# A change to a kernel

A Trainium2 kernel in raw Bass. Each change is traced through the code before it is run; then its result is given, and at the end why.

## The inputs

From the reference program:

~~~python
kernel_name = 'mk_vit_tower_d1_tok_img512_r4_ce720e'
~~~

The reference program's inputs, by name, type and shape:

~~~text
x: float32 [32, 3, 64, 64]
L0_tok_W: float32 [128, 768]
L0_tok_b: float32 [128]
L0_attn_L_param: float32 [128, 64]
L0_attn_P_left: float32 [128, 64, 2]
L0_attn_P_right: float32 [128, 2, 64]
L0_attn_B: float32 [128, 64]
L0_attn_C: float32 [128, 64]
L0_attn_D: float32 [128]
L0_attn_log_dt: float32 [128, 1]
L0_ffn_input_patterns: float32 [512, 128]
L0_ffn_process_input_weights: float32 [256, 512]
L0_ffn_process_values: float32 [256, 64]
L0_ffn_output_input_weights: float32 [512, 64]
L0_ffn_output_patterns: float32 [512, 128]
~~~

## The kernel

This version passes the check below. Parts that the changes do not touch are left out, as marked.

~~~python
import concourse.bass as bass
from concourse import mybir
from contextlib import ExitStack
FP32 = mybir.dt.float32
ALU = mybir.AluOpType
ACT = mybir.ActivationFunctionType
AX = mybir.AxisListType
P = 128
BATCH = 32
PATCHES = 16
TOK = BATCH * PATCHES
TILES = TOK // P
IMGS = P // PATCHES
KC = 6
STATE = 64
TAPS = PATCHES
N_IN, N_PROC, N_OUT, D_PV = 512, 256, 512, 64
K_IN, K_PROC, K_OUT = 64, 128, 64
EPS = 1e-5
GAUSS_MEAN = 0.3989
DENSITY_OUT = 0.2059
AIM_OUT, AIM_PROC = 53, 118
START_OUT = (2.95, 3.1)
STEPS_OUT = (1.0, 0.8)
STEPS_PROC = (1.0, 0.7)
TINY = 1e-30
PARTS_OUT, PARTS_PROC = 8, 4
RANKS = 24
LOW = -3.0e38
PICKED = -1.0e38
C_L, C_PL, C_PR, C_B, C_C = 0, STATE, 3 * STATE, 5 * STATE, 6 * STATE
C_D, C_DT = 7 * STATE, 7 * STATE + 1
C_TB = C_DT + 1
SSM_COLS = 7 * STATE + 3
LN1_AT = 3
class Layer:
    def __init__(self, sem, run):
        self.picked_in = sem(f"{run}_picked_in")
        self.picked_in_t = sem(f"{run}_picked_in_t")
        self.in_t = sem(f"{run}_in_t")
        self.z_proc = sem(f"{run}_z_proc")
        self.a_proc = sem(f"{run}_a_proc")
        self.top_proc = sem(f"{run}_top_proc")
        self.neg_max = sem(f"{run}_neg_max")
        self.exp_proc = sem(f"{run}_exp_proc")
        self.weights = sem(f"{run}_weights")
        self.inv_sum = sem(f"{run}_inv_sum")
        self.weights_t = sem(f"{run}_weights_t")
        self.w_t = sem(f"{run}_w_t")
        self.agg = sem(f"{run}_agg")
        self.agg_sb = sem(f"{run}_agg_sb")
        self.z_out = sem(f"{run}_z_out")
        self.a_out = sem(f"{run}_a_out")
        self.picked_out = sem(f"{run}_picked_out")
        self.picked_out_t = sem(f"{run}_picked_out_t")
        self.out_t = sem(f"{run}_out_t")
        self.y = sem(f"{run}_y")
        self.result = sem(f"{run}_result")
        self.stored = sem(f"{run}_stored")
def build(nc, x_t, w_t, ssm, ip_t, piw_t, pv, oiw_t, op, out):
    ctx = ExitStack()
    with ctx:
        def sb(name, shape, dtype=FP32):
            return ctx.enter_context(nc.sbuf_tensor(name, shape, dtype))
        def pb(name, shape):
            return ctx.enter_context(nc.psum_tensor(name, shape, FP32))
        def sem(name):
            return ctx.enter_context(nc.semaphore(name))
        xt = sb("xt", [P, KC, TOK])
        wt = sb("wt", [P, KC, P])
        par = sb("par", [P, SSM_COLS])
        ipt = sb("ipt", [P, N_IN])
        piwt = sb("piwt", [P, N_IN // P, N_PROC])
        pvs = sb("pvs", [P, N_PROC // P, D_PV])
        oiwt = sb("oiwt", [D_PV, N_OUT])
        ops = sb("ops", [P, N_OUT // P, P])
        ident = sb("ident", [P, P])
        iota = sb("iota", [P, RANKS])
        minus_half = sb("minus_half", [P, TILES])
        tiny = sb("tiny", [P, 1])
        ones_col = sb("ones_col", [P, 1])
        el = sb("el", [P, STATE])
        dt = sb("dt", [P, 1])
        hdt = sb("hdt", [P, 1])
        g = sb("g", [P, STATE])
        g_plus = sb("g_plus", [P, STATE])
        g_minus = sb("g_minus", [P, STATE])
        ig = sb("ig", [P, STATE])
        a_diag = sb("a_diag", [P, STATE])
        xu = sb("xu", [P, 2, STATE])
        yv = sb("yv", [P, 2, STATE])
        vx = sb("vx", [P, 4])
        one_minus = sb("one_minus", [P, 4])
        det = sb("det", [P, 4])
        xs = sb("xs", [P, 4, STATE])
        xh = sb("xh", [P, 2, STATE])
        xf = sb("xf", [P, 2, STATE])
        bi = sb("bi", [P, STATE])
        junk = sb("junk", [P, 6, STATE])
        wdot = sb("wdot", [P, 2])
        decayed = sb("decayed", [P, STATE])
        half_step = sb("half_step", [P, STATE])
        states = sb("states", [P, TAPS, STATE])
        cs = sb("cs", [P, TAPS, STATE])
        csum = sb("csum", [P, STATE])
        taps = sb("taps", [P, TAPS])
        tap0 = sb("tap0", [P, 1])
        tap_diag = sb("tap_diag", [P, TAPS, P])
        h_t = sb("h_t", [P, TOK])
        hsum, hsq, neg_mean, var1, rstd1, shift1 = (
            sb(name, [P, TILES]) for name in ("hsum", "hsq", "neg_mean", "var1", "rstd1", "shift1"))
        norm_junk = sb("norm_junk", [P, 2 * TILES, P])
        gelu_junk = sb("gelu_junk", [P, 1])
        stats = sb("stats", [P, TILES, 6])
        mv = sb("mv", [P, TILES, 2])
        vare = sb("vare", [P, TILES])
        rstd = sb("rstd", [P, TILES])
        xn = sb("xn", [P, TILES, P])
        xn_t = sb("xn_t", [P, TOK])
        h2_t = sb("h2_t", [P, TOK])
        xn2 = sb("xn2", [P, TILES, P])
        xn2_t = sb("xn2_t", [P, TOK])
        g1 = sb("g1", [P, TILES, N_IN])
        g2 = sb("g2", [P, TILES, N_PROC])
        g3 = sb("g3", [P, TILES, N_OUT])
# ... lines 126 to 150 left out
        after = sb("after", [P, 3 * TILES])
# ... lines 152 to 165 left out
        ps_h = pb("ps_h", [P, TOK])
        ps_c = pb("ps_c", [P, TOK])
        ps_t = [pb(f"ps_t{i}", [P, 4, P]) for i in range(2)]
        ps_z = [pb(f"ps_z{i}", [P, N_IN]) for i in range(2)]
        ps_q = [pb(f"ps_q{i}", [P, 2 * N_PROC]) for i in range(2)]
        ps_a = [ps_h, ps_c]
        s_par, s_w = sem("s_par"), sem("s_w")
        s_x = [sem(f"s_x{c}") for c in range(KC)]
        s_ip, s_piw, s_pv, s_oiw, s_op = (sem(n) for n in ("s_ip", "s_piw", "s_pv", "s_oiw", "s_op"))
        s_gelu_table = sem("s_gelu_table")
        s_zeroed, s_const = sem("s_zeroed"), sem("s_const")
        s_exp = sem("s_exp")
        s_dve = sem("s_dve")
        s_pool = sem("s_pool")
        s_state = sem("s_state")
        s_cs = sem("s_cs")
        s_tap = sem("s_tap")
        s_diag = sem("s_diag")
        s_h = sem("s_h")
        s_ht = sem("s_ht")
        s_htok = sem("s_htok")
        s_hsum, s_mean1, s_hsq, s_std1 = sem("s_hsum"), sem("s_mean1"), sem("s_hsq"), sem("s_std1")
        s_var, s_rstd = sem("s_var"), sem("s_rstd")
        s_xn, s_xnp, s_xnt = sem("s_xn"), sem("s_xnp"), sem("s_xnt")
        s_conv = sem("s_conv")
        s_h2 = sem("s_h2")
        s_h2tok = sem("s_h2tok")
        s_xn2, s_xn2p, s_xn2t = sem("s_xn2"), sem("s_xn2p"), sem("s_xn2t")
        s_z1, s_g1 = sem("s_z1"), sem("s_g1")
        s_guess = [[sem(f"s_guess{s}{n}") for n in range(3)] for s in range(3)]
        s_prepared = [[sem(f"s_prepared{s}{n}") for n in range(2)] for s in range(3)]
# ... lines 197 to 202 left out
        STEPS = (STEPS_OUT, STEPS_PROC, STEPS_OUT)
        WIDTH = (N_IN, N_PROC, N_OUT)
        PAIRS = ((0, 1), (2, 3))
        def on_dve(s, t):
            return s == 0 and t == 1
        def count_there(eng, s, n, t):
            if on_dve(s, t):
                eng.wait_ge(s_dve_count[n], 1)
            else:
                eng.wait_ge(s_count[s][n], t + 1 - (s == 0 and t > 1))
        block = ctx.enter_context(nc.Block())
        @block.sync
        def _(sp):
            sp.dma_start(par[:, :], ssm).then_inc(s_par, 16)
            for c in range(KC):
                sp.dma_start(xt[:, c, :], x_t[c]).then_inc(s_x[c], 16)
            sp.dma_start(ipt[:, :], ip_t).then_inc(s_ip, 16)
            sp.dma_start(piwt[:, :, :], piw_t).then_inc(s_piw, 16)
            sp.dma_start(pvs[:, :, :], pv).then_inc(s_pv, 16)
            sp.dma_start(oiwt[:, :], oiw_t).then_inc(s_oiw, 16)
            sp.dma_start(ops[:, :, :], op).then_inc(s_op, 16)
            def store(run):
                for n in range(2):
                    sp.wait_ge(run.result, n + 1)
                    sp.dma_start(out[:, n * 2 * P:(n + 1) * 2 * P],
                                 o_sb[:, n * 2 * P:(n + 1) * 2 * P]).then_inc(run.stored, 16)
                sp.wait_ge(run.stored, 32)
            store(fast)
            sp.wait_ge(s_redo, 1)
            with sp.If(sp.value_load(redo[0:1, 0:1]) != 0):
                store(general)
        @block.gpsimd
        def _(pool):
            G = nc.gpsimd
# ... lines 237 to 240 left out
            G.iota(iota[:, :], pattern=[[1, RANKS]], base=0, channel_multiplier=0,
                   allow_small_or_imprecise_dtypes=True).then_inc(s_const, 1)
            pool.wait_ge(s_zeroed, 1)
            G.affine_select(out=ident[:, :], in_=ident[:, :], compare_op=ALU.not_equal, fill=1.0,
                            base=0, pattern=[[-1, P]], channel_multiplier=1).then_inc(s_const, 1)
            pool.wait_ge(s_const, 5)
            def inv_std(n):
                pool.wait_ge(s_var, n + 1)
                G.tensor_tensor(rstd[:, n:n + 1], vare[:, n:n + 1], minus_half[:, 0:1],
                                ALU.pow).then_inc(s_rstd, 1)
            def norm1_mean():
                pool.wait_ge(s_hsum, TILES)
                G.tensor_scalar(neg_mean[:, :], hsum[:, :], -1.0 / P, 0.0, ALU.mult, ALU.add).then_inc(s_mean1, 1)
            def norm1_std():
                pool.wait_ge(s_hsq, TILES)
                G.tensor_scalar(var1[:, :], hsq[:, :], 1.0 / P, EPS, ALU.mult, ALU.add).then_inc(s_pool, 1)
                pool.wait_ge(s_pool, 1)
                G.tensor_tensor(rstd1[:, :], var1[:, :], minus_half[:, :], ALU.pow).then_inc(s_pool, 1)
                pool.wait_ge(s_pool, 2)
                G.tensor_tensor(shift1[:, :], neg_mean[:, :], rstd1[:, :], ALU.mult).then_inc(s_std1, 1)
            pool.wait_ge(s_par, 16)
            for k in range(TAPS):
                pool.wait_ge(s_state, k + 1)
                G.tensor_tensor(cs[:, k, :], par[:, C_C:C_C + STATE], states[:, k, :], ALU.mult).then_inc(s_cs, 1)
                if k == LN1_AT:
                    norm1_mean()
                if k == LN1_AT + 2:
                    norm1_std()
            for t in range(TILES):
                inv_std(t)
            def prepare(s, n, t):
                j = s * TILES + t
                width, density, aim = WIDTH[s], (0.3989 if s == 1 else DENSITY_OUT), (AIM_PROC if s == 1 else AIM_OUT)
                rate = STEPS[s][n] / (2.0 * width * GAUSS_MEAN * width * density)
                old = tiny[:, 0:1] if s == 1 and n == 0 else guess[:, j, n:n + 1]
                if on_dve(s, t):
                    factor, shift = 2 * rate, -2 * aim * rate
                else:
                    factor, shift = -rate, (width - 2 * aim) * rate
                G.tensor_scalar(slope[:, j, n:n + 1], gsum[:, j:j + 1], factor, 0.0,
                                ALU.mult, ALU.add).then_inc(s_prepared[s][n], 1)
                G.tensor_scalar(start[:, j, n:n + 1], gsum[:, j:j + 1], shift, old, ALU.mult, ALU.add).then_inc(s_prepared[s][n], 1)
# ... lines 283 to 308 left out
        def _(act):
            A = nc.scalar
            act.dma_start(wt[:, :, :], w_t).then_inc(s_w, 16)
            act.wait_ge(s_par, 16)
            A.activation(el[:, :], par[:, C_L:C_L + STATE], ACT.Exp).then_inc(s_exp, 1)
            A.activation(dt[:, :], par[:, C_DT:C_DT + 1], ACT.Exp).then_inc(s_exp, 1)
            def tap(k):
                act.wait_ge(s_cs, k + 1)
                A.activation(csum[:, :], cs[:, k, :], ACT.Identity, accum_out=taps[:, k:k + 1]).then_inc(s_tap, 1)
                value = taps[:, k:k + 1]
                if k == 0:
                    act.wait_ge(s_tap, 1)
                    A.activation(tap0[:, :], taps[:, 0:1], ACT.Identity,
                                 bias=par[:, C_D:C_D + 1]).then_inc(s_tap, 1)
                    value = tap0[:, :]
                act.wait_ge(s_tap, k + 2)
                A.activation(tap_diag[:, k, :], ident[:, :], ACT.Copy, scale=value).then_inc(s_diag, 1)
            act.wait_ge(s_const, 5)
            act.wait_ge(s_h, 1)
            A.activation(h_t[:, :], ps_h[:, :], ACT.Identity, bias=par[:, C_TB:C_TB + 1]).then_inc(s_ht, 1)
            for k in range(TAPS):
                tap(k)
                if k == LN1_AT:
                    act.wait_ge(s_htok, TILES)
                    for t in range(TILES):
                        A.activation(norm_junk[:, t, :], ps_t[0][:, t, :], ACT.Identity,
                                     accum_out=hsum[:, t:t + 1]).then_inc(s_hsum, 1)
                if k == LN1_AT + 1:
                    act.wait_ge(s_mean1, 1)
                    for t in range(TILES):
                        A.activation(norm_junk[:, TILES + t, :], ps_t[0][:, t, :], ACT.Square,
                                     bias=neg_mean[:, t:t + 1], accum_out=hsq[:, t:t + 1]).then_inc(s_hsq, 1)
                if k == LN1_AT + 3:
                    act.wait_ge(s_std1, 1)
                    for t in range(TILES):
                        A.activation(xn[:, t, :], ps_t[0][:, t, :], ACT.Identity, bias=shift1[:, t:t + 1],
                                     scale=rstd1[:, t:t + 1]).then_inc(s_xn, 1)
                if k == LN1_AT + 4:
                    act.wait_ge(s_xnp, TILES)
                    A.activation(xn_t[:, :], ps_t[1][:, :, :], ACT.Copy).then_inc(s_xnt, 1)
            A.activation(gelu_junk[:, :], tiny[:, :], ACT.Gelu).then_inc(s_gelu_table, 1)
            for n, pair in enumerate(PAIRS):
                act.wait_ge(s_xn2p, 2 * n + 2)
                A.activation(xn2_t[:, n * 2 * P:(n + 1) * 2 * P], ps_q[n][:, 0:2 * P], ACT.Copy).then_inc(s_xn2t, 1)
            def count(s, n, t, src):
                j = s * TILES + t
                if s == 1 and n == 0:
                    at = tiny[:, 0:1]
                else:
                    act.wait_ge(s_guess[s][n], 2 * (t + 1) if s == 1 else t + 1)
                    at = guess[:, j, n:n + 1]
                if n == 0 and t >= 2 and not on_dve(s, t - 2):
                    count_there(act, s, 2, t - 2)
                elif n == 0 and t < 2 and s:
                    count_there(act, s - 1, 2, t + 2)
                A.activation(sign_out[:, t % 2, 0:WIDTH[s]], src[:, t, :], ACT.Sign, scale=-1.0, bias=at,
                             accum_out=counted[:, j, n:n + 1]).then_inc(s_count[s][n], 1)
            def move_in(run, t):
                act.wait_ge(run.picked_in_t, t + 1)
                A.activation(rt[:, t % 2, :], ps_t[t % 2][:, :, :], ACT.Copy).then_inc(run.in_t, 1)
            def gelu_proc(run, t):
                act.wait_ge(run.z_proc, t + 1)
                j = TILES + t
                A.activation(g2[:, t, :], ps_q[t % 2][:, 0:N_PROC], ACT.Gelu,
                             accum_out=gsum[:, j:j + 1]).then_inc(run.a_proc, 1)
            def exp_proc(run, t):
                act.wait_ge(run.top_proc, t + 1)
                A.mul(neg_max[:, t:t + 1], top8[:, t, 0:1], -1.0).then_inc(run.neg_max, 1)
                act.wait_ge(run.neg_max, t + 1)
                A.activation(e2[:, t, :], g2[:, t, :], ACT.Exp, bias=neg_max[:, t:t + 1]).then_inc(run.exp_proc, 1)
            def move_weights(run, t):
                act.wait_ge(run.weights_t, t + 1)
                A.activation(rt[:, t % 2, 0:N_PROC], ps_t[t % 2][:, 0:2, :], ACT.Copy).then_inc(run.w_t, 1)
            def move_agg(run, t):
                act.wait_ge(run.agg, t + 1)
                A.activation(agg_t[:, t, :], ps_a[t % 2][0:D_PV, 0:P], ACT.Copy).then_inc(run.agg_sb, 1)
# ... lines 385 to 390 left out
            def move_out(run, t):
                act.wait_ge(run.picked_out_t, t + 1)
                A.activation(rt3[:, :, t * P:(t + 1) * P], ps_t[t % 2][:, :, :], ACT.Copy).then_inc(run.out_t, 1)
            def gelu_in(t):
                act.wait_ge(s_z1, t + 1)
                act.wait_ge(s_rstd, t + 1)
                A.activation(g1[:, t, :], ps_z[t % 2][:, :], ACT.Gelu, scale=rstd[:, t:t + 1],
                             accum_out=gsum[:, t:t + 1]).then_inc(s_g1, 1)
            gelu_in(0)
            gelu_in(1)
# ... lines 401 to 459 left out
        def _(dve):
            V = nc.vector
            steps = [0]
            def step(ins):
                ins.then_inc(s_dve, 1)
                steps[0] += 1
                return steps[0]
            def after_step(n):
                dve.wait_ge(s_dve, n)
            vr = par[:, C_PR:C_PR + 2 * STATE].rearrange("p (i n) -> p i n", i=2)
            pl = par[:, C_PL:C_PL + 2 * STATE].rearrange("p (i n) -> p i n", i=2)
            def dot(out_, u, v, j):
                return V.scalar_tensor_tensor(out=junk[:, j, :], in0=u, scalar=1.0, in1=v, op0=ALU.mult,
                                              op1=ALU.mult, accum_out=out_)
            dve.wait_ge(s_par, 16)
            dve.wait_ge(s_exp, 2)
            n = step(V.tensor_scalar(hdt[:, :], dt[:, :], 0.5, None, ALU.mult))
            after_step(n)
            n = step(V.tensor_scalar(g[:, :], el[:, :], hdt[:, 0:1], None, ALU.mult))
            after_step(n)
            n = step(V.tensor_scalar(g_plus[:, :], g[:, :], 1.0, None, ALU.add))
            step(V.tensor_scalar(g_minus[:, :], g[:, :], -1.0, 1.0, ALU.mult, ALU.add))
            after_step(n)
            n = step(V.reciprocal(ig[:, :], g_plus[:, :]))
            after_step(n)
            for i in range(2):
                step(V.scalar_tensor_tensor(out=xu[:, i, :], in0=pl[:, i, :], scalar=hdt[:, 0:1], in1=ig[:, :],
                                            op0=ALU.mult, op1=ALU.mult))
            step(V.scalar_tensor_tensor(out=bi[:, :], in0=par[:, C_B:C_B + STATE], scalar=dt[:, 0:1],
                                        in1=ig[:, :], op0=ALU.mult, op1=ALU.mult))
            for i in range(2):
                n = step(V.tensor_tensor(yv[:, i, :], vr[:, i, :], ig[:, :], ALU.mult))
            step(V.tensor_tensor(a_diag[:, :], g_minus[:, :], ig[:, :], ALU.mult))
            after_step(n)
            for i in range(2):
                for j in range(2):
                    n = step(dot(vx[:, 2 * i + j:2 * i + j + 1], vr[:, i, :], xu[:, j, :], 2 * i + j))
            for i in range(2):
                step(dot(wdot[:, i:i + 1], vr[:, i, :], bi[:, :], 4 + i))
            after_step(n)
            n = step(V.tensor_scalar(one_minus[:, :], vx[:, :], -1.0, 1.0, ALU.mult, ALU.add))
            step(V.tensor_tensor(det[:, 1:2], vx[:, 1:2], vx[:, 2:3], ALU.mult))
            after_step(n)
            n = step(V.tensor_tensor(det[:, 0:1], one_minus[:, 0:1], one_minus[:, 3:4], ALU.mult))
            after_step(n)
            n = step(V.tensor_tensor(det[:, 2:3], det[:, 0:1], det[:, 1:2], ALU.subtract))
            after_step(n)
            n = step(V.reciprocal(det[:, 3:4], det[:, 2:3]))
            after_step(n)
            column = ((one_minus[:, 3:4], vx[:, 2:3]), (vx[:, 1:2], one_minus[:, 0:1]))
            for j in range(2):
                for i in range(2):
                    n = step(V.tensor_scalar(xs[:, 2 * j + i, :], xu[:, i, :], column[j][i], det[:, 3:4],
                                             ALU.mult, ALU.mult))
            after_step(n)
            for j in range(2):
                n = step(V.tensor_tensor(xh[:, j, :], xs[:, 2 * j, :], xs[:, 2 * j + 1, :], ALU.add))
            after_step(n)
            n = step(V.scalar_tensor_tensor(out=half_step[:, :], in0=xh[:, 0, :], scalar=wdot[:, 0:1],
                                            in1=bi[:, :], op0=ALU.mult, op1=ALU.add))
            step(V.tensor_scalar(xf[:, :, :], xh[:, :, :], 2.0, None, ALU.mult))
            after_step(n)
            V.scalar_tensor_tensor(out=states[:, 0, :], in0=xh[:, 1, :], scalar=wdot[:, 1:2],
                                   in1=half_step[:, :], op0=ALU.mult, op1=ALU.add).then_inc(s_state, 1)
            for k in range(1, TAPS):
                dve.wait_ge(s_state, k)
                s = states[:, k - 1, :]
                step(dot(wdot[:, 0:1], yv[:, 0, :], s, 0))
                n = step(V.tensor_tensor(decayed[:, :], a_diag[:, :], s, ALU.mult))
                m = step(dot(wdot[:, 1:2], yv[:, 1, :], s, 1))
                after_step(n)
                n = step(V.scalar_tensor_tensor(out=half_step[:, :], in0=xf[:, 0, :], scalar=wdot[:, 0:1],
                                                in1=decayed[:, :], op0=ALU.mult, op1=ALU.add))
                after_step(n)
                V.scalar_tensor_tensor(out=states[:, k, :], in0=xf[:, 1, :], scalar=wdot[:, 1:2],
                                       in1=half_step[:, :], op0=ALU.mult, op1=ALU.add).then_inc(s_state, 1)
            dve.wait_ge(s_conv, 1)
            for n in range(2):
                V.tensor_tensor(h2_t[:, n * 2 * P:(n + 1) * 2 * P], ps_c[:, n * 2 * P:(n + 1) * 2 * P],
                                h_t[:, n * 2 * P:(n + 1) * 2 * P], ALU.add).then_inc(s_h2, 1)
            for n, pair in enumerate(PAIRS):
                dve.wait_ge(s_h2tok, n + 1)
                for t in pair:
                    m = step(V.bn_stats(out=stats[:, t, :], in_=ps_t[n][:, t % 2, :]))
                for t in pair:
                    after_step(m - (pair[1] - t))
                    step(V.bn_aggr(out=mv[:, t, :], in_=stats[:, t, :]))
                for t in pair:
                    after_step(steps[0] - (pair[1] - t))
                    V.tensor_scalar(xn2[:, t, :], ps_t[n][:, t % 2, :], mv[:, t, 0:1], None,
                                    ALU.subtract).then_inc(s_xn2, 1)
                for t in pair:
                    V.tensor_scalar(vare[:, t:t + 1], mv[:, t, 1:2], EPS, None, ALU.add).then_inc(s_var, 1)
            def count_above(s, n, t, src):
                j = s * TILES + t
                dve.wait_ge(s_guess[s][n], t + 1)
                V.tensor_scalar(above_out[:, :], src[:, t, :], guess[:, j, n:n + 1], None, ALU.is_gt, ALU.add,
                                accum_out=counted[:, j, n:n + 1]).then_inc(s_dve_count[n], 1)
            def candidates(s, pair, src, parts):
                width = WIDTH[s]
# ... lines 560 to 617 left out
            def finish_weights(run, t, mask, scalar, op0):
                dve.wait_ge(run.exp_proc, t + 1)
                V.scalar_tensor_tensor(out=p2[:, t, :], in0=mask, scalar=scalar, in1=e2[:, t, :],
                                       op0=op0, op1=ALU.mult, accum_out=sum_p[:, t:t + 1]).then_inc(run.weights, 1)
                dve.wait_ge(run.weights, t + 1)
                V.reciprocal(inv_sum[:, t:t + 1], sum_p[:, t:t + 1]).then_inc(run.inv_sum, 1)
            dve.wait_ge(s_const, 5)
            for n in range(3):
                count_above(0, n, 1, g1)
            for pair in PAIRS:
# ... lines 628 to 678 left out
            with dve.If(dve.value_load(redo[0:1, 0:1]) != 0):
# ... lines 680 to 687 left out
                def keep_marked(src, t, done):
                    V.scalar_tensor_tensor(out=r1[:, t, :], in0=left[:, :], scalar=PICKED, in1=src[:, t, :],
                                           op0=ALU.is_le, op1=ALU.mult).then_inc(done, 1)
                    dve.wait_ge(done, t + 1)
# ... lines 692 to 700 left out
                for t in range(TILES):
                    dve.wait_ge(general.a_out, t + 1)
                    mark_largest(g3[:, t, :], N_OUT, K_OUT)
                    keep_marked(g3, t, general.picked_out)
                dve.wait_ge(fast.stored, 32)
                results(general)
        @block.tensor
        def _(pe):
            T = nc.tensor
            pe.wait_ge(s_w, 16)
            for c in range(KC):
                pe.wait_ge(s_x[c], 16)
                last = T.matmul(ps_h[:, :], wt[:, c, :], xt[:, c, :], start=(c == 0), stop=(c == KC - 1))
            last.then_inc(s_h, 1)
            pe.wait_ge(s_const, 5)
            pe.wait_ge(s_ht, 1)
            for t in range(TILES):
                T.transpose(ps_t[0][:, t, :], h_t[:, t * P:(t + 1) * P], ident[:, :]).then_inc(s_htok, 1)
            for t in range(TILES):
                pe.wait_ge(s_xn, t + 1)
                T.transpose(ps_t[1][:, t, :], xn[:, t, :], ident[:, :]).then_inc(s_xnp, 1)
            pe.wait_ge(s_xnt, 1)
            src = xn_t[:, :].rearrange("p (b n) -> p b n", b=BATCH)
            dst = ps_c[:, :].rearrange("p (b n) -> p b n", b=BATCH)
            for k in range(TAPS):
                pe.wait_ge(s_diag, k + 1)
                last = T.matmul(dst[:, :, k:], tap_diag[:, k, :], src[:, :, 0:PATCHES - k],
                                start=(k == 0), stop=(k == TAPS - 1))
            last.then_inc(s_conv, 1)
            for n, pair in enumerate(PAIRS):
                pe.wait_ge(s_h2, n + 1)
                for t in pair:
                    last = T.transpose(ps_t[n][:, t % 2, :], h2_t[:, t * P:(t + 1) * P], ident[:, :])
                last.then_inc(s_h2tok, 1)
            pe.wait_ge(s_ip, 16)
            for n, pair in enumerate(PAIRS):
                for t in pair:
                    pe.wait_ge(s_xn2, t + 1)
                    T.transpose(ps_q[n][:, (t % 2) * P:(t % 2 + 1) * P], xn2[:, t, :],
                                ident[:, :]).then_inc(s_xn2p, 1)
            for n, pair in enumerate(PAIRS):
                pe.wait_ge(s_xn2t, n + 1)
                for t in pair:
                    if t >= 2:
                        pe.wait_ge(s_g1, t - 1)
                    T.matmul(ps_z[t % 2][:, :], xn2_t[:, t * P:(t + 1) * P], ipt[:, :], start=True,
                             stop=True).then_inc(s_z1, 1)
            def transposes(src, t, chunks, done):
                for c in range(chunks):
                    last = T.transpose(ps_t[t % 2][:, c, :], src[:, t, c * P:(c + 1) * P], ident[:, :])
                last.then_inc(done, 1)
            def layer(run):
                pe.wait_ge(s_piw, 16)
# ... lines 754 to 809 left out
def kernel(**inputs):
# ... lines 811 to 829 left out
    aps = [nc.dram_tensor(k, v.shape, mybir.dt.from_np(v.dtype), kind="ExternalInput").ap()
           for k, v in arrays.items()]
    out = nc.dram_tensor("out", (P, TOK), FP32, kind="ExternalOutput").ap()
# ... lines 833 to 836 left out
~~~

## The check

Each version is built for the chip and then run in the instruction-level simulator with its race detector on. The run must end, and the outputs must be finite and agree with the reference within bounds. A version can fail by a data race, a semaphore race, a deadlock, NaN or inf, wrong values, a read of memory that it has not written, or a refusal by the build. The simulator fills memory that was never written with NaN and refuses most reads of bytes that still belong to an earlier tile. The race detector takes semaphore waits and drains, with what follows from them, as order. Queue order serves between TensorE's matmuls and transposes, except in the row-tile case below; on another engine it does not order a compute instruction's write after an earlier compute instruction's read, whatever the distance. It also counts as data races, when nothing orders them, two engines on one PSUM bank and 32-partition quadrant, reads included; two matmuls from different row tiles of one tiling mode into one bank and quadrant; and two Pool instructions in which different Q7 cores both read or both write the same 16 partitions, the cores being counted from each operand's start partition. A wait on an engine's compute instruction covers its earlier compute instructions. Most reads of SBUF or PSUM bytes last written under another tensor's name are refused, padding included.

## Change 1, to the kernel above

~~~diff
--- before.py
+++ after.py
@@ -14,6 +14,7 @@
 KC = 6
 STATE = 64
 TAPS = PATCHES
+HALF = TAPS // 2
 N_IN, N_PROC, N_OUT, D_PV = 512, 256, 512, 64
 K_IN, K_PROC, K_OUT = 64, 128, 64
 EPS = 1e-5
@@ -32,7 +33,9 @@
 C_D, C_DT = 7 * STATE, 7 * STATE + 1
 C_TB = C_DT + 1
 SSM_COLS = 7 * STATE + 3
-LN1_AT = 3
+NORM1_AT = 3
+DVE_DIAG = 12
+WARM = 18
 class Layer:
     def __init__(self, sem, run):
         self.picked_in = sem(f"{run}_picked_in")
@@ -75,6 +78,7 @@
         oiwt = sb("oiwt", [D_PV, N_OUT])
         ops = sb("ops", [P, N_OUT // P, P])
         ident = sb("ident", [P, P])
+        centre = sb("centre", [P, P])
         iota = sb("iota", [P, RANKS])
         minus_half = sb("minus_half", [P, TILES])
         tiny = sb("tiny", [P, 1])
@@ -92,34 +96,39 @@
         vx = sb("vx", [P, 4])
         one_minus = sb("one_minus", [P, 4])
         det = sb("det", [P, 4])
-        xs = sb("xs", [P, 4, STATE])
-        xh = sb("xh", [P, 2, STATE])
+        own = sb("own", [P, 4])
+        other = sb("other", [P, 4])
+        xs = sb("xs", [P, 2, STATE])
         xf = sb("xf", [P, 2, STATE])
         bi = sb("bi", [P, STATE])
-        junk = sb("junk", [P, 6, STATE])
+        junk = sb("junk", [P, 8, STATE])
+        bdot = sb("bdot", [P, 2])
+        half_bdot = sb("half_bdot", [P, 2])
         wdot = sb("wdot", [P, 2])
-        decayed = sb("decayed", [P, STATE])
-        half_step = sb("half_step", [P, STATE])
-        states = sb("states", [P, TAPS, STATE])
-        cs = sb("cs", [P, TAPS, STATE])
+        udot = sb("udot", [P, 2])
+        decayed_x = sb("decayed_x", [P, STATE])
+        decayed_y = sb("decayed_y", [P, STATE])
+        half_x = sb("half_x", [P, STATE])
+        half_y = sb("half_y", [P, STATE])
+        states = sb("states", [P, HALF, STATE])
+        adjoint = sb("adjoint", [P, 2, STATE])
+        cs = sb("cs", [P, HALF, STATE])
         csum = sb("csum", [P, STATE])
         taps = sb("taps", [P, TAPS])
         tap0 = sb("tap0", [P, 1])
         tap_diag = sb("tap_diag", [P, TAPS, P])
         h_t = sb("h_t", [P, TOK])
-        hsum, hsq, neg_mean, var1, rstd1, shift1 = (
-            sb(name, [P, TILES]) for name in ("hsum", "hsq", "neg_mean", "var1", "rstd1", "shift1"))
-        norm_junk = sb("norm_junk", [P, 2 * TILES, P])
-        gelu_junk = sb("gelu_junk", [P, 1])
+        hsq, var1, rstd1 = (sb(name, [P, TILES]) for name in ("hsq", "var1", "rstd1"))
         stats = sb("stats", [P, TILES, 6])
         mv = sb("mv", [P, TILES, 2])
+        norm_junk = sb("norm_junk", [P, TILES, P])
+        gelu_junk = sb("gelu_junk", [P, 1])
         vare = sb("vare", [P, TILES])
         rstd = sb("rstd", [P, TILES])
         xn = sb("xn", [P, TILES, P])
         xn_t = sb("xn_t", [P, TOK])
         h2_t = sb("h2_t", [P, TOK])
-        xn2 = sb("xn2", [P, TILES, P])
-        xn2_t = sb("xn2_t", [P, TOK])
+        ipc = sb("ipc", [P, N_IN])
         g1 = sb("g1", [P, TILES, N_IN])
         g2 = sb("g2", [P, TILES, N_PROC])
         g3 = sb("g3", [P, TILES, N_OUT])
@@ -178,19 +187,27 @@
         s_dve = sem("s_dve")
         s_pool = sem("s_pool")
         s_state = sem("s_state")
+        s_adjoint = sem("s_adjoint")
+        s_ig = sem("s_ig")
+        s_y = sem("s_y")
+        s_decayed_x = sem("s_decayed_x")
+        s_decayed_y = sem("s_decayed_y")
         s_cs = sem("s_cs")
         s_tap = sem("s_tap")
+        s_late_tap = sem("s_late_tap")
         s_diag = sem("s_diag")
+        s_late_diag = sem("s_late_diag")
+        s_warm = sem("s_warm")
         s_h = sem("s_h")
         s_ht = sem("s_ht")
         s_htok = sem("s_htok")
-        s_hsum, s_mean1, s_hsq, s_std1 = sem("s_hsum"), sem("s_mean1"), sem("s_hsq"), sem("s_std1")
+        s_hsq, s_std1 = sem("s_hsq"), sem("s_std1")
+        s_ipc_z, s_ipc = sem("s_ipc_z"), sem("s_ipc")
         s_var, s_rstd = sem("s_var"), sem("s_rstd")
         s_xn, s_xnp, s_xnt = sem("s_xn"), sem("s_xnp"), sem("s_xnt")
         s_conv = sem("s_conv")
         s_h2 = sem("s_h2")
         s_h2tok = sem("s_h2tok")
-        s_xn2, s_xn2p, s_xn2t = sem("s_xn2"), sem("s_xn2p"), sem("s_xn2t")
         s_z1, s_g1 = sem("s_z1"), sem("s_g1")
         s_guess = [[sem(f"s_guess{s}{n}") for n in range(3)] for s in range(3)]
         s_prepared = [[sem(f"s_prepared{s}{n}") for n in range(2)] for s in range(3)]
@@ -210,6 +227,8 @@
                 eng.wait_ge(s_dve_count[n], 1)
             else:
                 eng.wait_ge(s_count[s][n], t + 1 - (s == 0 and t > 1))
+        vr = par[:, C_PR:C_PR + 2 * STATE].rearrange("p (i n) -> p i n", i=2)
+        pl = par[:, C_PL:C_PL + 2 * STATE].rearrange("p (i n) -> p i n", i=2)
         block = ctx.enter_context(nc.Block())
         @block.sync
         def _(sp):
@@ -244,30 +263,32 @@
             G.affine_select(out=ident[:, :], in_=ident[:, :], compare_op=ALU.not_equal, fill=1.0,
                             base=0, pattern=[[-1, P]], channel_multiplier=1).then_inc(s_const, 1)
             pool.wait_ge(s_const, 5)
-            def inv_std(n):
-                pool.wait_ge(s_var, n + 1)
-                G.tensor_tensor(rstd[:, n:n + 1], vare[:, n:n + 1], minus_half[:, 0:1],
-                                ALU.pow).then_inc(s_rstd, 1)
-            def norm1_mean():
-                pool.wait_ge(s_hsum, TILES)
-                G.tensor_scalar(neg_mean[:, :], hsum[:, :], -1.0 / P, 0.0, ALU.mult, ALU.add).then_inc(s_mean1, 1)
+            G.tensor_scalar(centre[:, :], ident[:, :], -1.0 / P, None, ALU.add).then_inc(s_const, 1)
             def norm1_std():
                 pool.wait_ge(s_hsq, TILES)
                 G.tensor_scalar(var1[:, :], hsq[:, :], 1.0 / P, EPS, ALU.mult, ALU.add).then_inc(s_pool, 1)
                 pool.wait_ge(s_pool, 1)
-                G.tensor_tensor(rstd1[:, :], var1[:, :], minus_half[:, :], ALU.pow).then_inc(s_pool, 1)
-                pool.wait_ge(s_pool, 2)
-                G.tensor_tensor(shift1[:, :], neg_mean[:, :], rstd1[:, :], ALU.mult).then_inc(s_std1, 1)
-            pool.wait_ge(s_par, 16)
-            for k in range(TAPS):
+                G.tensor_tensor(rstd1[:, :], var1[:, :], minus_half[:, :], ALU.pow).then_inc(s_std1, 1)
+            pool.wait_ge(s_ig, 2)
+            for i in range(2):
+                G.tensor_tensor(yv[:, i, :], vr[:, i, :], ig[:, :], ALU.mult).then_inc(s_y, 1)
+            G.tensor_tensor(a_diag[:, :], g_minus[:, :], ig[:, :], ALU.mult).then_inc(s_y, 1)
+            pool.wait_ge(s_y, 3)
+            G.tensor_tensor(decayed_y[:, :], a_diag[:, :], par[:, C_C:C_C + STATE], ALU.mult).then_inc(s_decayed_y, 1)
+            for k in range(HALF):
                 pool.wait_ge(s_state, k + 1)
+                if k < HALF - 1:
+                    G.tensor_tensor(decayed_x[:, :], a_diag[:, :], states[:, k, :], ALU.mult).then_inc(s_decayed_x, 1)
+                    pool.wait_ge(s_adjoint, k + 1)
+                    G.tensor_tensor(decayed_y[:, :], a_diag[:, :], adjoint[:, k % 2, :],
+                                    ALU.mult).then_inc(s_decayed_y, 1)
                 G.tensor_tensor(cs[:, k, :], par[:, C_C:C_C + STATE], states[:, k, :], ALU.mult).then_inc(s_cs, 1)
-                if k == LN1_AT:
-                    norm1_mean()
-                if k == LN1_AT + 2:
+                if k == NORM1_AT:
                     norm1_std()
-            for t in range(TILES):
-                inv_std(t)
+            for n in range(2):
+                pool.wait_ge(s_var, n + 1)
+                G.tensor_tensor(rstd[:, 2 * n:2 * n + 2], vare[:, 2 * n:2 * n + 2], minus_half[:, 0:2],
+                                ALU.pow).then_inc(s_rstd, 1)
             def prepare(s, n, t):
                 j = s * TILES + t
                 width, density, aim = WIDTH[s], (0.3989 if s == 1 else DENSITY_OUT), (AIM_PROC if s == 1 else AIM_OUT)
@@ -312,6 +333,10 @@
             act.wait_ge(s_par, 16)
             A.activation(el[:, :], par[:, C_L:C_L + STATE], ACT.Exp).then_inc(s_exp, 1)
             A.activation(dt[:, :], par[:, C_DT:C_DT + 1], ACT.Exp).then_inc(s_exp, 1)
+            act.wait_ge(s_const, 6)
+            A.activation(gelu_junk[:, :], tiny[:, :], ACT.Gelu).then_inc(s_gelu_table, 1)
+            def diagonal(k, value):
+                A.activation(tap_diag[:, k, :], ident[:, :], ACT.Copy, scale=value).then_inc(s_diag, 1)
             def tap(k):
                 act.wait_ge(s_cs, k + 1)
                 A.activation(csum[:, :], cs[:, k, :], ACT.Identity, accum_out=taps[:, k:k + 1]).then_inc(s_tap, 1)
@@ -322,34 +347,27 @@
                                  bias=par[:, C_D:C_D + 1]).then_inc(s_tap, 1)
                     value = tap0[:, :]
                 act.wait_ge(s_tap, k + 2)
-                A.activation(tap_diag[:, k, :], ident[:, :], ACT.Copy, scale=value).then_inc(s_diag, 1)
-            act.wait_ge(s_const, 5)
+                diagonal(k, value)
             act.wait_ge(s_h, 1)
             A.activation(h_t[:, :], ps_h[:, :], ACT.Identity, bias=par[:, C_TB:C_TB + 1]).then_inc(s_ht, 1)
-            for k in range(TAPS):
+            act.wait_ge(s_htok, TILES)
+            for t in range(TILES):
+                A.activation(norm_junk[:, t, :], ps_t[0][:, t, :], ACT.Square,
+                             accum_out=hsq[:, t:t + 1]).then_inc(s_hsq, 1)
+            tap(0)
+            act.wait_ge(s_ipc_z, 1)
+            A.activation(ipc[:, :], ps_z[0][:, :], ACT.Copy).then_inc(s_ipc, 1)
+            act.wait_ge(s_std1, 1)
+            for t in range(TILES):
+                A.activation(xn[:, t, :], ps_t[0][:, t, :], ACT.Copy, scale=rstd1[:, t:t + 1]).then_inc(s_xn, 1)
+            tap(1)
+            act.wait_ge(s_xnp, TILES)
+            A.activation(xn_t[:, :], ps_t[1][:, :, :], ACT.Copy).then_inc(s_xnt, 1)
+            for k in range(2, HALF):
                 tap(k)
-                if k == LN1_AT:
-                    act.wait_ge(s_htok, TILES)
-                    for t in range(TILES):
-                        A.activation(norm_junk[:, t, :], ps_t[0][:, t, :], ACT.Identity,
-                                     accum_out=hsum[:, t:t + 1]).then_inc(s_hsum, 1)
-                if k == LN1_AT + 1:
-                    act.wait_ge(s_mean1, 1)
-                    for t in range(TILES):
-                        A.activation(norm_junk[:, TILES + t, :], ps_t[0][:, t, :], ACT.Square,
-                                     bias=neg_mean[:, t:t + 1], accum_out=hsq[:, t:t + 1]).then_inc(s_hsq, 1)
-                if k == LN1_AT + 3:
-                    act.wait_ge(s_std1, 1)
-                    for t in range(TILES):
-                        A.activation(xn[:, t, :], ps_t[0][:, t, :], ACT.Identity, bias=shift1[:, t:t + 1],
-                                     scale=rstd1[:, t:t + 1]).then_inc(s_xn, 1)
-                if k == LN1_AT + 4:
-                    act.wait_ge(s_xnp, TILES)
-                    A.activation(xn_t[:, :], ps_t[1][:, :, :], ACT.Copy).then_inc(s_xnt, 1)
-            A.activation(gelu_junk[:, :], tiny[:, :], ACT.Gelu).then_inc(s_gelu_table, 1)
-            for n, pair in enumerate(PAIRS):
-                act.wait_ge(s_xn2p, 2 * n + 2)
-                A.activation(xn2_t[:, n * 2 * P:(n + 1) * 2 * P], ps_q[n][:, 0:2 * P], ACT.Copy).then_inc(s_xn2t, 1)
+            for k in range(HALF, DVE_DIAG):
+                act.wait_ge(s_late_tap, k - HALF + 1)
+                diagonal(k, taps[:, k:k + 1])
             def count(s, n, t, src):
                 j = s * TILES + t
                 if s == 1 and n == 0:
@@ -393,7 +411,7 @@
                 A.activation(rt3[:, :, t * P:(t + 1) * P], ps_t[t % 2][:, :, :], ACT.Copy).then_inc(run.out_t, 1)
             def gelu_in(t):
                 act.wait_ge(s_z1, t + 1)
-                act.wait_ge(s_rstd, t + 1)
+                act.wait_ge(s_rstd, t // 2 + 1)
                 A.activation(g1[:, t, :], ps_z[t % 2][:, :], ACT.Gelu, scale=rstd[:, t:t + 1],
                              accum_out=gsum[:, t:t + 1]).then_inc(s_g1, 1)
             gelu_in(0)
@@ -466,8 +484,6 @@
                 return steps[0]
             def after_step(n):
                 dve.wait_ge(s_dve, n)
-            vr = par[:, C_PR:C_PR + 2 * STATE].rearrange("p (i n) -> p i n", i=2)
-            pl = par[:, C_PL:C_PL + 2 * STATE].rearrange("p (i n) -> p i n", i=2)
             def dot(out_, u, v, j):
                 return V.scalar_tensor_tensor(out=junk[:, j, :], in0=u, scalar=1.0, in1=v, op0=ALU.mult,
                                               op1=ALU.mult, accum_out=out_)
@@ -478,61 +494,87 @@
             n = step(V.tensor_scalar(g[:, :], el[:, :], hdt[:, 0:1], None, ALU.mult))
             after_step(n)
             n = step(V.tensor_scalar(g_plus[:, :], g[:, :], 1.0, None, ALU.add))
-            step(V.tensor_scalar(g_minus[:, :], g[:, :], -1.0, 1.0, ALU.mult, ALU.add))
-            after_step(n)
-            n = step(V.reciprocal(ig[:, :], g_plus[:, :]))
-            after_step(n)
+            V.tensor_scalar(g_minus[:, :], g[:, :], -1.0, 1.0, ALU.mult, ALU.add).then_inc(s_ig, 1)
+            after_step(n)
+            V.reciprocal(ig[:, :], g_plus[:, :]).then_inc(s_ig, 1)
+            dve.wait_ge(s_ig, 2)
             for i in range(2):
-                step(V.scalar_tensor_tensor(out=xu[:, i, :], in0=pl[:, i, :], scalar=hdt[:, 0:1], in1=ig[:, :],
-                                            op0=ALU.mult, op1=ALU.mult))
-            step(V.scalar_tensor_tensor(out=bi[:, :], in0=par[:, C_B:C_B + STATE], scalar=dt[:, 0:1],
-                                        in1=ig[:, :], op0=ALU.mult, op1=ALU.mult))
-            for i in range(2):
-                n = step(V.tensor_tensor(yv[:, i, :], vr[:, i, :], ig[:, :], ALU.mult))
-            step(V.tensor_tensor(a_diag[:, :], g_minus[:, :], ig[:, :], ALU.mult))
+                n = step(V.scalar_tensor_tensor(out=xu[:, i, :], in0=pl[:, i, :], scalar=hdt[:, 0:1], in1=ig[:, :],
+                                                op0=ALU.mult, op1=ALU.mult))
+            m = step(V.scalar_tensor_tensor(out=bi[:, :], in0=par[:, C_B:C_B + STATE], scalar=dt[:, 0:1],
+                                            in1=ig[:, :], op0=ALU.mult, op1=ALU.mult))
             after_step(n)
             for i in range(2):
                 for j in range(2):
                     n = step(dot(vx[:, 2 * i + j:2 * i + j + 1], vr[:, i, :], xu[:, j, :], 2 * i + j))
+            after_step(m)
             for i in range(2):
-                step(dot(wdot[:, i:i + 1], vr[:, i, :], bi[:, :], 4 + i))
+                m = step(dot(bdot[:, i:i + 1], vr[:, i, :], bi[:, :], 4 + i))
             after_step(n)
             n = step(V.tensor_scalar(one_minus[:, :], vx[:, :], -1.0, 1.0, ALU.mult, ALU.add))
-            step(V.tensor_tensor(det[:, 1:2], vx[:, 1:2], vx[:, 2:3], ALU.mult))
-            after_step(n)
-            n = step(V.tensor_tensor(det[:, 0:1], one_minus[:, 0:1], one_minus[:, 3:4], ALU.mult))
-            after_step(n)
-            n = step(V.tensor_tensor(det[:, 2:3], det[:, 0:1], det[:, 1:2], ALU.subtract))
-            after_step(n)
-            n = step(V.reciprocal(det[:, 3:4], det[:, 2:3]))
-            after_step(n)
-            column = ((one_minus[:, 3:4], vx[:, 2:3]), (vx[:, 1:2], one_minus[:, 0:1]))
-            for j in range(2):
+            step(V.tensor_tensor(det[:, 0:1], vx[:, 1:2], vx[:, 2:3], ALU.mult))
+            after_step(n + 1)
+            n = step(V.scalar_tensor_tensor(out=det[:, 1:2], in0=one_minus[:, 0:1], scalar=one_minus[:, 3:4],
+                                            in1=det[:, 0:1], op0=ALU.mult, op1=ALU.subtract))
+            step(V.tensor_scalar(half_bdot[:, :], bdot[:, :], 0.5, None, ALU.mult))
+            after_step(n)
+            n = step(V.reciprocal(det[:, 2:3], det[:, 1:2]))
+            after_step(n)
+            step(V.tensor_scalar(own[:, :], one_minus[:, :], det[:, 2:3], 2.0, ALU.mult, ALU.mult))
+            n = step(V.tensor_scalar(other[:, :], vx[:, :], det[:, 2:3], 2.0, ALU.mult, ALU.mult))
+            after_step(n)
+            step(V.tensor_scalar(xs[:, 0, :], xu[:, 0, :], own[:, 3:4], None, ALU.mult))
+            n = step(V.tensor_scalar(xs[:, 1, :], xu[:, 1, :], own[:, 0:1], None, ALU.mult))
+            after_step(n - 1)
+            step(V.scalar_tensor_tensor(out=xf[:, 0, :], in0=xu[:, 1, :], scalar=other[:, 2:3], in1=xs[:, 0, :],
+                                        op0=ALU.mult, op1=ALU.add))
+            after_step(n)
+            n = step(V.scalar_tensor_tensor(out=xf[:, 1, :], in0=xu[:, 0, :], scalar=other[:, 1:2], in1=xs[:, 1, :],
+                                            op0=ALU.mult, op1=ALU.add))
+            after_step(n - 1)
+            n = step(V.scalar_tensor_tensor(out=half_x[:, :], in0=xf[:, 0, :], scalar=half_bdot[:, 0:1],
+                                            in1=bi[:, :], op0=ALU.mult, op1=ALU.add))
+            def dots(out_, m, v, j):
                 for i in range(2):
-                    n = step(V.tensor_scalar(xs[:, 2 * j + i, :], xu[:, i, :], column[j][i], det[:, 3:4],
-                                             ALU.mult, ALU.mult))
-            after_step(n)
-            for j in range(2):
-                n = step(V.tensor_tensor(xh[:, j, :], xs[:, 2 * j, :], xs[:, 2 * j + 1, :], ALU.add))
-            after_step(n)
-            n = step(V.scalar_tensor_tensor(out=half_step[:, :], in0=xh[:, 0, :], scalar=wdot[:, 0:1],
-                                            in1=bi[:, :], op0=ALU.mult, op1=ALU.add))
-            step(V.tensor_scalar(xf[:, :, :], xh[:, :, :], 2.0, None, ALU.mult))
-            after_step(n)
-            V.scalar_tensor_tensor(out=states[:, 0, :], in0=xh[:, 1, :], scalar=wdot[:, 1:2],
-                                   in1=half_step[:, :], op0=ALU.mult, op1=ALU.add).then_inc(s_state, 1)
-            for k in range(1, TAPS):
-                dve.wait_ge(s_state, k)
-                s = states[:, k - 1, :]
-                step(dot(wdot[:, 0:1], yv[:, 0, :], s, 0))
-                n = step(V.tensor_tensor(decayed[:, :], a_diag[:, :], s, ALU.mult))
-                m = step(dot(wdot[:, 1:2], yv[:, 1, :], s, 1))
-                after_step(n)
-                n = step(V.scalar_tensor_tensor(out=half_step[:, :], in0=xf[:, 0, :], scalar=wdot[:, 0:1],
-                                                in1=decayed[:, :], op0=ALU.mult, op1=ALU.add))
-                after_step(n)
-                V.scalar_tensor_tensor(out=states[:, k, :], in0=xf[:, 1, :], scalar=wdot[:, 1:2],
-                                       in1=half_step[:, :], op0=ALU.mult, op1=ALU.add).then_inc(s_state, 1)
+                    n = step(dot(out_[:, i:i + 1], m[:, i, :], v, j + i))
+                return n
+            after_step(n - 1)
+            done_y = dots(udot, xf, par[:, C_C:C_C + STATE], 2)
+            after_step(n)
+            V.scalar_tensor_tensor(out=states[:, 0, :], in0=xf[:, 1, :], scalar=half_bdot[:, 1:2],
+                                   in1=half_x[:, :], op0=ALU.mult, op1=ALU.add).then_inc(s_state, 1)
+            dve.wait_ge(s_y, 3)
+            for k in range(HALF):
+                more_x = k < HALF - 1
+                if more_x:
+                    dve.wait_ge(s_state, k + 1)
+                    done_x = dots(wdot, yv, states[:, k, :], 6)
+                if k:
+                    dve.wait_ge(s_adjoint, k)
+                    done_y = dots(udot, xf, adjoint[:, (k - 1) % 2, :], 2)
+                if more_x:
+                    after_step(done_x)
+                    dve.wait_ge(s_decayed_x, k + 1)
+                    half_x_at = step(V.scalar_tensor_tensor(out=half_x[:, :], in0=xf[:, 0, :], scalar=wdot[:, 0:1],
+                                                            in1=decayed_x[:, :], op0=ALU.mult, op1=ALU.add))
+                after_step(done_y)
+                dve.wait_ge(s_decayed_y, k + 1)
+                half_y_at = step(V.scalar_tensor_tensor(out=half_y[:, :], in0=yv[:, 0, :], scalar=udot[:, 0:1],
+                                                        in1=decayed_y[:, :], op0=ALU.mult, op1=ALU.add))
+                if more_x:
+                    after_step(half_x_at)
+                    V.scalar_tensor_tensor(out=states[:, k + 1, :], in0=xf[:, 1, :], scalar=wdot[:, 1:2],
+                                           in1=half_x[:, :], op0=ALU.mult, op1=ALU.add).then_inc(s_state, 1)
+                after_step(half_y_at)
+                V.scalar_tensor_tensor(out=adjoint[:, k % 2, :], in0=yv[:, 1, :], scalar=udot[:, 1:2],
+                                       in1=half_y[:, :], op0=ALU.mult, op1=ALU.add).then_inc(s_adjoint, 1)
+            dve.wait_ge(s_adjoint, HALF)
+            for k in range(HALF, TAPS):
+                dot(taps[:, k:k + 1], adjoint[:, (HALF - 1) % 2, :], states[:, k - HALF, :], k - HALF).then_inc(s_late_tap, 1)
+            dve.wait_ge(s_const, 6)
+            for k in range(DVE_DIAG, TAPS):
+                dve.wait_ge(s_late_tap, k - HALF + 1)
+                V.tensor_scalar(tap_diag[:, k, :], ident[:, :], taps[:, k:k + 1], None, ALU.mult).then_inc(s_late_diag, 1)
             dve.wait_ge(s_conv, 1)
             for n in range(2):
                 V.tensor_tensor(h2_t[:, n * 2 * P:(n + 1) * 2 * P], ps_c[:, n * 2 * P:(n + 1) * 2 * P],
@@ -543,13 +585,10 @@
                     m = step(V.bn_stats(out=stats[:, t, :], in_=ps_t[n][:, t % 2, :]))
                 for t in pair:
                     after_step(m - (pair[1] - t))
-                    step(V.bn_aggr(out=mv[:, t, :], in_=stats[:, t, :]))
-                for t in pair:
-                    after_step(steps[0] - (pair[1] - t))
-                    V.tensor_scalar(xn2[:, t, :], ps_t[n][:, t % 2, :], mv[:, t, 0:1], None,
-                                    ALU.subtract).then_inc(s_xn2, 1)
-                for t in pair:
-                    V.tensor_scalar(vare[:, t:t + 1], mv[:, t, 1:2], EPS, None, ALU.add).then_inc(s_var, 1)
+                    k = step(V.bn_aggr(out=mv[:, t, :], in_=stats[:, t, :]))
+                after_step(k)
+                V.tensor_scalar(vare[:, 2 * n:2 * n + 2], mv[:, 2 * n:2 * n + 2, 1], EPS, None,
+                                ALU.add).then_inc(s_var, 1)
             def count_above(s, n, t, src):
                 j = s * TILES + t
                 dve.wait_ge(s_guess[s][n], t + 1)
@@ -621,7 +660,6 @@
                                        op0=op0, op1=ALU.mult, accum_out=sum_p[:, t:t + 1]).then_inc(run.weights, 1)
                 dve.wait_ge(run.weights, t + 1)
                 V.reciprocal(inv_sum[:, t:t + 1], sum_p[:, t:t + 1]).then_inc(run.inv_sum, 1)
-            dve.wait_ge(s_const, 5)
             for n in range(3):
                 count_above(0, n, 1, g1)
             for pair in PAIRS:
@@ -707,15 +745,22 @@
         @block.tensor
         def _(pe):
             T = nc.tensor
+            pe.wait_ge(s_const, 6)
+            for _ in range(WARM):
+                last = T.matmul(ps_h[:, 0:P], ident[:, :], ident[:, :], start=True, stop=True)
+            last.then_inc(s_warm, 1)
+            pe.wait_ge(s_warm, 1)
             pe.wait_ge(s_w, 16)
             for c in range(KC):
                 pe.wait_ge(s_x[c], 16)
                 last = T.matmul(ps_h[:, :], wt[:, c, :], xt[:, c, :], start=(c == 0), stop=(c == KC - 1))
             last.then_inc(s_h, 1)
-            pe.wait_ge(s_const, 5)
             pe.wait_ge(s_ht, 1)
             for t in range(TILES):
-                T.transpose(ps_t[0][:, t, :], h_t[:, t * P:(t + 1) * P], ident[:, :]).then_inc(s_htok, 1)
+                T.matmul(ps_t[0][:, t, :], h_t[:, t * P:(t + 1) * P], centre[:, :], start=True,
+                         stop=True).then_inc(s_htok, 1)
+            pe.wait_ge(s_ip, 16)
+            T.matmul(ps_z[0][:, :], centre[:, :], ipt[:, :], start=True, stop=True).then_inc(s_ipc_z, 1)
             for t in range(TILES):
                 pe.wait_ge(s_xn, t + 1)
                 T.transpose(ps_t[1][:, t, :], xn[:, t, :], ident[:, :]).then_inc(s_xnp, 1)
@@ -723,7 +768,10 @@
             src = xn_t[:, :].rearrange("p (b n) -> p b n", b=BATCH)
             dst = ps_c[:, :].rearrange("p (b n) -> p b n", b=BATCH)
             for k in range(TAPS):
-                pe.wait_ge(s_diag, k + 1)
+                if k < DVE_DIAG:
+                    pe.wait_ge(s_diag, k + 1)
+                else:
+                    pe.wait_ge(s_late_diag, k - DVE_DIAG + 1)
                 last = T.matmul(dst[:, :, k:], tap_diag[:, k, :], src[:, :, 0:PATCHES - k],
                                 start=(k == 0), stop=(k == TAPS - 1))
             last.then_inc(s_conv, 1)
@@ -732,18 +780,12 @@
                 for t in pair:
                     last = T.transpose(ps_t[n][:, t % 2, :], h2_t[:, t * P:(t + 1) * P], ident[:, :])
                 last.then_inc(s_h2tok, 1)
-            pe.wait_ge(s_ip, 16)
-            for n, pair in enumerate(PAIRS):
-                for t in pair:
-                    pe.wait_ge(s_xn2, t + 1)
-                    T.transpose(ps_q[n][:, (t % 2) * P:(t % 2 + 1) * P], xn2[:, t, :],
-                                ident[:, :]).then_inc(s_xn2p, 1)
-            for n, pair in enumerate(PAIRS):
-                pe.wait_ge(s_xn2t, n + 1)
+                if n == 0:
+                    pe.wait_ge(s_ipc, 1)
                 for t in pair:
                     if t >= 2:
                         pe.wait_ge(s_g1, t - 1)
-                    T.matmul(ps_z[t % 2][:, :], xn2_t[:, t * P:(t + 1) * P], ipt[:, :], start=True,
+                    T.matmul(ps_z[t % 2][:, :], h2_t[:, t * P:(t + 1) * P], ipc[:, :], start=True,
                              stop=True).then_inc(s_z1, 1)
             def transposes(src, t, chunks, done):
                 for c in range(chunks):
~~~

### Trace

1. The diff in order.
   - Constants: `HALF` = 8, `NORM1_AT` = 3, `DVE_DIAG` = 12, `WARM` = 18.
   - Buffers: adds `centre`, `own`, `other`, `bdot`, `half_bdot`, `udot`, `decayed_x/y`, `half_x/y`, `adjoint[2]`, `ipc`; halves `states` and `cs`; drops `xh`, `xn2`, `xn2_t`, `hsum`, `neg_mean`, `shift1`.
   - Semaphores: ten added, five or so removed.
   - Pool: computes `centre`, `yv`, `a_diag`, `decayed_x/y`, `cs` for 8 taps, paired `rstd`.
   - ACT: early Gelu load, Square on centred PSUM, `ipc`, taps 0-7, diagonals 8-11.
   - DVE: new setup algebra, state and adjoint loops, late taps, diagonals 12-15, paired `vare`.
   - PE: warm matmuls on `ps_h`, matmuls with `centre` into `ps_t[0]` and `ps_z[0]`, and z from `h2_t` and `ipc`.

2. DVE setup. With vx at n, the two `bdot` dots are n+1 and n+2, waiting on m for `bi`. `one_minus` becomes n, `det[0]` is n+1, and `after_step(n + 1)` covers both before `det[1]` = om0·om3 − vx1·vx2. The reciprocal waits for `det[1]`, `own` and `other` wait for the reciprocal, and `xs` waits for `other`. `xf[0]` = xu1·other2 + xu0·own3 and `xf[1]` = xu0·other1 + xu1·own0. The old columns gave xu0·om3 + xu1·vx2 and xu0·vx1 + xu1·om0, later doubled; the factor 2.0 now sits in own/other. `half_bdot` cancels the 2 for `states[0]`. Same values.

3. Do the `n - 1` waits name the right steps? `xs[0]` is n−1 and `xf[0]` reads `xs[0]`. After `xf[1]` is n, `after_step(n - 1)` names `xf[0]`, read by `half_x`. After `half_x` is n, `after_step(n - 1)` names `xf[1]`, read by the `udot` dots. The `n` inside `dots` is local, so the next `after_step(n)` still names `half_x`. `half_bdot` was issued before the awaited reciprocal. Each operand is complete when read.

4. Pool drops `pool.wait_ge(s_par, 16)` yet reads `vr`, in `par`. Its `pool.wait_ge(s_ig, 2)` needs two DVE increments issued after DVE's own `s_par` wait, so the DMA is ordered by transitivity. `g_minus` gives the first and `ig` the second, both from DVE, so 2 covers both. `pool.wait_ge(s_y, 3)` precedes the read of `a_diag`; DVE waits the same before using `yv`.

5. Loop at k=0. DVE waits `s_state` 1, writes `wdot`, waits `s_decayed_x` 1; Pool produced it after `s_state` 1. DVE waits `s_decayed_y` 1, which is Pool's a·C product before the loop. It writes `states[1]`, then `adjoint[0]` (`s_adjoint` 1). Pool meanwhile waits for `s_adjoint` 1, then overwrites `decayed_y`. Had DVE finished reading the old `decayed_y`? Yes: `after_step(half_y_at)` precedes that adjoint write. `decayed_x` is rewritten after `s_state` 2, itself behind `after_step(half_x_at)`.

6. Middle trip k=2. DVE rewrites `adjoint[0]`. Pool's read of it was its k=0 multiply, increment 2 of `s_decayed_y`; DVE has waited for 3. DVE's own read was the k=1 dots, covered by `after_step(done_y)`. `wdot[1]` was read by the `states[2]` write, awaited by `s_state` 3; `udot[1]` by the adjoint write, awaited by `s_adjoint` 2. `half_x` and `half_y` are guarded by the same two waits, and junk 2,3 and 6,7 by the awaited done_x and done_y. No unordered rewrite remains here.

7. Last trip k=7: `more_x` is false. DVE needs `s_adjoint` 7 and `s_decayed_y` 8; Pool supplies 1 + 7 = 8. It writes `adjoint[1]`, `s_adjoint` 8. The late dot for k=15 reads `states[7]`, whose `s_state` 8 DVE never waits for. Is it stale? `states[7]` was issued at k=6 before that trip's adjoint write, and DVE waited for `s_adjoint` 7 and 8; a wait on an instruction covers its earlier ones. The late dots use junk 0..7, every earlier writer being awaited.

8. The algebra of the late taps: the state step is a·s + xf0(yv0·s) + xf1(yv1·s); its transpose is a·c + yv0(xf0·c) + yv1(xf1·c), exactly the half_y and adjoint lines. Eight transposed steps dotted with states[k−8] give tap k.

9. Diagonals. ACT increments `s_diag` for k=0..11, giving 12; PE waits at most 12, then `s_late_diag` 1..4 against four DVE increments. `s_late_tap` reaches 8; ACT waits 1..4 and DVE 5..8. `tap(k)` still ends with `s_tap` k+2, covering `csum` reuse. Columns of `taps` and slices of `tap_diag` written by ACT and DVE are disjoint.

10. Cycle between ACT, Pool and PE? ACT: `s_h`, `s_htok`, Square, tap(0) on `s_cs` 1, `s_ipc_z`, `s_std1`. Pool reaches `norm1_std` at k=3, waiting for `s_hsq` 4, which ACT gives before anything but `s_h` and `s_htok`. PE gives `s_ipc_z` after input DMAs and no later ACT work. The DVE recurrence waits only for Pool. Progress holds.

11. PSUM. Warm matmuls write `ps_h` columns 0:128 and PE waits `s_warm` before the real group with start=True. In `ps_t[0]` four single start=True matmuls share a bank; the Trainium skill's PSUM page says start clears bits, not data, and none accumulates later. ACT reads only after `s_htok` 4. `ps_z[0]` is read by ACT and rewritten by PE after `s_ipc` 1. The h2 transposes into `ps_t[0]` and `ps_t[1]` come after `s_conv`-dependent `s_h2`, behind `s_xnt`, thus after ACT's reads. DVE reads `ps_t[n]` while PE uses `ps_z` and the other bank.

12. Removal of `s_xn2` took away the wait covering DVE's reads of `ps_t`. What orders the layer's later transposes into `ps_t`? Their source, the picked input, is made by DVE after `bn_stats`; the printed `picked_in` semaphores suggest that wait, though the layer body is left out. In the printed part, `s_g1` 1 needs `s_rstd` 1, then `s_var` 1, after DVE's pair-0 reads.

13. Normalisation. h_t.T @ centre, with centre = I − 1/P, is the centred token row; Square sum over P plus EPS is the variance. `centre` is symmetric, so `ipc` = centre @ ip, and h2_t.T @ ipc equals the centred h2 times ip. `mv[:, 2n:2n+2, 1]` is a legal strided two-column read after both aggregates. `s_rstd` waits are 1,1,2,2 against two Pool increments. PE holds z for t=2 until `s_g1` 1, whose pair-0 chain needs only `s_h2tok` 1. Pair 1's transposes precede that wait.

14. Constants: `centre` adds the sixth `s_const` increment after Pool's wait for 5, and PE, ACT and DVE wait 6 before `ident`, `tiny` or `centre`. SBUF shrinks; semaphores stay below the 256 on the core, of which some are reserved. Omitted uses of `s_pool` cannot be seen.

15. Weighing: no printed line yields a fault. The riskiest access is the two-slot `adjoint` rewrite against Pool's read, held by `dve.wait_ge(s_decayed_y, k + 1)`. Residual doubt is the unseen layer code and small rounding changes in selection. The forecast is a pass.

Verdict before the run: it passes the check (chance of passing: 87 in 100).

### Result

The version passed the check.

## Why change 1 passed

A near version failed with a data race:

~~~text
PsumBankConflict: PSUM bank conflict (core 0): Activation READ(ps_t0) and the earlier PE WRITE(ps_t0) both use PSUM bank 2, partitions 0-31, and nothing orders them: the earlier instruction is PE instruction #28 and engine Activation is only synchronized with PE instructions through #25.
Prior Instruction I-1847 :  PE Matmult out=[dt.float32@ps_t0_set+384:[[512, 128], [1, 128]]] in=[dt.float32@centre_set:[[128, 128], [1, 128]], dt.float32@h_t_set+384:[[512, 128], [1, 128]]] start_tensor_calc=True stop_tensor_calc=True tile_size=(128, 128) tile_position=(0, 0)  update:S[s_htok]++1
[cut]
~~~

From that version to this one:

~~~diff
--- before.py
+++ after.py
@@ -351,6 +351,6 @@
             act.wait_ge(s_h, 1)
             A.activation(h_t[:, :], ps_h[:, :], ACT.Identity, bias=par[:, C_TB:C_TB + 1]).then_inc(s_ht, 1)
+            act.wait_ge(s_htok, TILES)
             for t in range(TILES):
-                act.wait_ge(s_htok, t + 1)
                 A.activation(norm_junk[:, t, :], ps_t[0][:, t, :], ACT.Square,
                              accum_out=hsq[:, t:t + 1]).then_inc(s_hsq, 1)
~~~

The centred tokens land in `ps_t[0]`, shape `[P, 4, P]` in FP32: 4 × 128 × 4 = 2048 bytes, one whole PSUM bank. PE fills it with four matmuls, each incrementing `s_htok`, and ACT then reads slice by slice for the `Square` sums. `act.wait_ge(s_htok, TILES)` before the loop holds the first read until all four writes are done.

The near version waited `act.wait_ge(s_htok, t + 1)` inside the loop. That covers the slice being read, but not the matmuls still writing other columns of the same bank. The message shows this. PE instruction #28 writes `ps_t0_set+384`, the slice of t = 3, while ACT is synchronized only through #25. Counting 18 warm matmuls and 6 for `ps_h`, #25 to #28 are the four `centre` matmuls, so ACT had waited for `s_htok` 1 only.

The deciding rule is that two engines may not touch one PSUM bank and 32-partition quadrant unordered, even at disjoint columns. It stands in the check, in the message (bank 2, partitions 0-31) and in the Trainium skill's PSUM page, which measured disjoint columns colliding on trn2. The near version on a chip: not run. The pass also needs the adjoint handshake, where `dve.wait_ge(s_decayed_y, k + 1)` orders Pool's read before the slot is rewritten.

The trace in hindsight. The forecast was right. Step 11 decided it with "ACT reads only after `s_htok` 4", but it weighed the shared bank only for the start bits, not for PE and ACT meeting in it, and step 15 ranked the `adjoint` slot as riskiest.

Step 10 is false in "before anything but `s_h` and `s_htok`": ACT also waits for `s_par` 16 and `s_const` 6 first, both supplied without ACT. Step 13 is false in "needs only `s_h2tok` 1": `s_g1` 1 also needs `s_z1` 1, and so `s_ipc` 1. Neither makes a cycle.

Step 12 rested partly on the left-out layer body and a guess from semaphore names. The pass settles, in the simulator, its doubt on later `ps_t` writes, and step 15's doubts on unseen code and rounding.

To carry over. When a per-slice PE producer and an ACT reader share one PSUM bank and 32-partition quadrant, check that the reader waits for the last write there that nothing orders after its read, not only for the write of its own slice.
